# A change to a kernel

A Trainium2 kernel in raw Bass. Each change is traced through the code before it is run; then its result is given, and at the end why.

## The inputs

From the reference program:

~~~python
kernel_name = 'mk_prb_d1_jaxref_r8_a2012c'
_drawn_inputs = setup_inputs
def setup_inputs(seed: int=0):
    np.random.seed(seed)
    _w = jnp.asarray
    def _L0_attn_setup():
        import jax, jax.numpy as jnp
        import numpy as np
        NUM_HEADS = 16
        EPS = 1e-06
        def _phi(x):
            return jax.nn.elu(x) + 1.0
        key = jax.random.key(seed)
        ks = jax.random.split(key, 5)
        B, L, D = (4, 1024, 128)
        scale = 0.02
        return {'x': jax.random.normal(ks[0], (B, L, D), dtype=jnp.float32), 'Wq': jax.random.normal(ks[1], (D, D), dtype=jnp.float32) * scale, 'Wk': jax.random.normal(ks[2], (D, D), dtype=jnp.float32) * scale, 'Wv': jax.random.normal(ks[3], (D, D), dtype=jnp.float32) * scale, 'Wo': jax.random.normal(ks[4], (D, D), dtype=jnp.float32) * scale}
    _L0_attn_in = _L0_attn_setup()
    def _L0_ffn_setup():
        import jax, jax.numpy as jnp
        import numpy as np
        B, S, D, H, O, E, K = (4, 256, 128, 256, 128, 8, 2)
        key = jax.random.key(seed)
        ks = jax.random.split(key, 8)
        x = jax.random.normal(ks[0], (B, S, D), dtype=jnp.float32)
        gate_w = jax.random.uniform(ks[1], (E, D), dtype=jnp.float32, minval=-1, maxval=1) * np.sqrt(6.0 / D)
        gate_b = jnp.zeros((E,), dtype=jnp.float32)
        w1 = jax.random.uniform(ks[2], (E, D, H), dtype=jnp.float32, minval=-1, maxval=1) * np.sqrt(6.0 / D)
        b1 = jnp.zeros((E, H), dtype=jnp.float32)
        w2 = jax.random.uniform(ks[3], (E, H, O), dtype=jnp.float32, minval=-1, maxval=1) * np.sqrt(6.0 / H)
        b2 = jnp.zeros((E, O), dtype=jnp.float32)
        return {'x': x, 'gate_w': gate_w, 'gate_b': gate_b, 'w1': w1, 'b1': b1, 'w2': w2, 'b2': b2}
    _L0_ffn_in = _L0_ffn_setup()
    _d = {'L0_attn_x': _L0_attn_in['x'], 'L0_attn_Wq': _L0_attn_in['Wq'], 'L0_attn_Wk': _L0_attn_in['Wk'], 'L0_attn_Wv': _L0_attn_in['Wv'], 'L0_attn_Wo': _L0_attn_in['Wo'], 'L0_ffn_gate_w': _L0_ffn_in['gate_w'], 'L0_ffn_gate_b': _L0_ffn_in['gate_b'], 'L0_ffn_w1': _L0_ffn_in['w1'], 'L0_ffn_b1': _L0_ffn_in['b1'], 'L0_ffn_w2': _L0_ffn_in['w2'], 'L0_ffn_b2': _L0_ffn_in['b2']}
    _x0 = _d['L0_attn_x']
    _d['L0_attn_x'] = jax.random.normal(jax.random.fold_in(jax.random.key(seed), 1), (8, 256, 128), dtype=_x0.dtype)
    del _x0
    return _d
def setup_inputs(seed=0):
    import zlib
    import numpy as np
    out = dict(_drawn_inputs(seed))
    spreads = {'L0_ffn_gate_b': (0.0, 0.1), 'L0_ffn_b1': (0.0, 0.1), 'L0_ffn_b2': (0.0, 0.1)}
    factors = {'L0_attn_Wq': 8.0, 'L0_attn_Wk': 8.0, 'L0_attn_Wv': 8.0, 'L0_attn_Wo': 8.0}
    for name, (base, spread) in spreads.items():
        noise = np.random.default_rng([zlib.crc32(name.encode()), seed]).standard_normal(out[name].shape)
        drawn = base * np.exp(spread * noise) if base else spread * noise
        out[name] = jnp.asarray(drawn.astype(out[name].dtype))
    for name, factor in factors.items():
        out[name] = (out[name] * factor).astype(out[name].dtype)
    return out
~~~

## The kernel

This version passes the check below. Parts that the changes do not touch are left out, as marked.

~~~python
from contextlib import ExitStack
import numpy as np
import concourse.bass as bass
from concourse import mybir
F32 = mybir.dt.float32
F32R = mybir.dt.float32r
U32 = mybir.dt.uint32
ALU = mybir.AluOpType
ACT = mybir.ActivationFunctionType
AX_X = mybir.AxisListType.X
P = 128
HEADS = 16
TOP = 2
# ... lines 14 to 18 left out
    ident = np.eye(D, dtype=np.float32)
    same_head = (head[:, None] == head[None, :]).astype(np.float32)
    of_head = (head[:, None] == np.arange(HEADS)[None, :]).astype(np.float32)
    ramp = np.broadcast_to(np.arange(8, dtype=np.float32), (D, 8))
    return np.ascontiguousarray(np.concatenate([ident, same_head, of_head, ramp], axis=1))
def linear_attention_with_top2_experts(nc, x, wkvg, wq, wo, gate_b, w1, b1, w2, b2, consts, gates_dram, out):
    B, S, D = x.shape
    E, _, H = w1.shape
    T = B * S // P
    NBLK = T // 4
    BW = 4 * P
    R = S // P
    KC = H // P
    KVG = 2 * D + E
    NV = D + HEADS
    UNITS = E * NBLK
    PAIRS = E // 2
    UPP = 2 * NBLK
# ... lines 37 to 41 left out
    with ExitStack() as ctx:
        def sb(name, shape, dt=F32):
            return ctx.enter_context(nc.sbuf_tensor(name, shape, dt))
        def sem(name):
            return ctx.enter_context(nc.semaphore(name))
        x_tok = sb("x_tok", [P, T, D])
        xn = sb("xn", [P, T, D])
        x_hi = sb("x_hi", [P, T * P], F32R)
        x_lo = sb("x_lo", [P, T * P], F32R)
        cst = sb("cst", [P, D + NV + 8])
        wkvg_f = sb("wkvg_f", [P, KVG])
        wkvg_hi = sb("wkvg_hi", [P, KVG], F32R)
        wkvg_lo = sb("wkvg_lo", [P, KVG], F32R)
        wq_f = sb("wq_f", [P, D])
        wq_hi = sb("wq_hi", [P, D], F32R)
        wq_lo = sb("wq_lo", [P, D], F32R)
        wo_f = sb("wo_f", [P, D])
        gate_bias = sb("gate_bias", [P, E])
        b2_f = sb("b2_f", [P, E])
        w1_f = [sb(f"w1_f{i}", [P, H]) for i in range(2)]
        w2_f = [sb(f"w2_f{i}", [P, KC * D]) for i in range(2)]
        b1_f = [sb(f"b1_f{i}", [P, KC]) for i in range(2)]
        w1_hi = [sb(f"w1_hi{i}", [P, H], F32R) for i in range(2)]
        w1_lo = [sb(f"w1_lo{i}", [P, H], F32R) for i in range(2)]
        w2_hi = [sb(f"w2_hi{i}", [P, KC * D], F32R) for i in range(2)]
        w2_lo = [sb(f"w2_lo{i}", [P, KC * D], F32R) for i in range(2)]
# ... lines 68 to 75 stand in the diff
        vext = sb("vext", [P, T, NV])
        kv = sb("kv", [P, B, NV])
        den = sb("den", [P, T, HEADS])
        rden = sb("rden", [P, T, HEADS])
        att = sb("att", [P, T, D])
        attT = sb("attT", [P, T * P])
        logits = sb("logits", [P, T, E])
        top8 = sb("top8", [P, T, 8])
        idx8 = sb("idx8", [P, T, 8], U32)
        idxf = sb("idxf", [P, T, 8])
        shifted = sb("shifted", [P, T, E])
        expd = sb("expd", [P, T, E])
        expsum = sb("expsum", [P, T])
        rexpsum = sb("rexpsum", [P, T])
        is_first = sb("is_first", [P, T, E])
        is_second = sb("is_second", [P, T, E])
        picked = sb("picked", [P, T, E])
        gated = sb("gated", [P, T, E])
        gates = sb("gates", [P, E, T])
        gatesT = sb("gatesT", [P, P])
        gate_row = [sb(f"gate_row{i}", [P, T * P]) for i in range(2)]
        h_hi = [sb(f"h_hi{i}", [P, KC, BW], F32R) for i in range(2)]
        h_lo = [sb(f"h_lo{i}", [P, KC, BW], F32R) for i in range(2)]
        y = [sb(f"y{i}", [P, BW]) for i in range(4)]
        acc = sb("acc", [P, T * P])
        res = sb("res", [P, T, D])
        ident = cst[:, 0:D]
# ... lines 103 to 115 stand in the diff
        gate_b_in = sem("gate_b_in")
        b1_in = [sem(f"b1_in{i}") for i in range(2)]
        b2_in = sem("b2_in")
        wkvg_in = sem("wkvg_in")
        wq_in = sem("wq_in")
# ... lines 121 to 131 stand in the diff
        xn_pool_done = sem("xn_pool_done")
        xT_done = sem("xT_done")
        xhi_done = sem("xhi_done")
        xlo_done = sem("xlo_done")
# ... lines 136 to 139 left out
        w1_hi_done = sem("w1_hi_done")
        w1_split = sem("w1_split")
        w2_hi_done = sem("w2_hi_done")
        w2_split = sem("w2_split")
        q_done = sem("q_done")
        qneg_done = sem("qneg_done")
        qexp_done = sem("qexp_done")
        qf_done = sem("qf_done")
# ... lines 148 to 150 left out
        v_done = sem("v_done")
        kf_done = sem("kf_done")
        logits_done = sem("logits_done")
        kv_done = sem("kv_done")
        kvmask_done = sem("kvmask_done")
# ... lines 156 to 159 left out
        attT_done = sem("attT_done")
        attT_copied = sem("attT_copied")
        wo_done = sem("wo_done")
        residual_done = sem("residual_done")
        top_done = sem("top_done")
        idx_done = sem("idx_done")
        gate_step = sem("gate_step")
        exp_done = sem("exp_done")
        gates_done = sem("gates_done")
        gatesT_done = sem("gatesT_done")
        gatesT_copied = sem("gatesT_copied")
        gates_out = sem("gates_out")
        gate_row_in = [sem(f"gate_row_in{i}") for i in range(2)]
        l1_done = sem("l1_done")
        relu_done = sem("relu_done")
        hhi_done = sem("hhi_done")
        hlo_done = sem("hlo_done")
# ... lines 177 to 182 stand in the diff
        block = ctx.enter_context(nc.Block())
        def blk_cols(k):
            return slice(k * BW, (k + 1) * BW)
        def past(u, first):
            return not isinstance(u, int) or u >= first
        @block.sync
        def _(sp):
            for k in range(NBLK):
                sp.dma_start(x_tok[:, 4 * k:4 * k + 4, :].rearrange("p (b r) d -> p b r d", r=R),
                             x_view[:, 2 * k:2 * k + 2]).then_inc(x_in[k], 16)
            sp.dma_start(wo_f[:], wo).then_inc(wo_in, 16)
            def load_weights(e, par):
                sp.dma_start(w1_f[par][:], w1_rows[bass.ds(e * D, D), :]).then_inc(w1_in[par], 16)
                sp.dma_start(w2_f[par][:].rearrange("p (c o) -> p c o", c=KC), w2_view[:, bass.ds(e * KC, KC), :]
                             ).then_inc(w2_in[par], 16)
            def load_bias(e, par):
                sp.dma_start(b1_f[par][:], b1[bass.ds(e * P, P), :]).then_inc(b1_in[par], 16)
# ... lines 200 to 202 left out
            sp.wait_ge(gatesT_copied, 1)
            sp.dma_start(gates_dram, gatesT[:]).then_inc(gates_out, 16)
            sp.wait_ge(gates_out, 16)
            def load_gate_row(e, par):
                sp.dma_start(gate_row[par][:].rearrange("p (t c) -> p t c", c=P),
                             gates_dram[bass.ds(e * T, T), :].partition_broadcast(P)
                             ).then_inc(gate_row_in[par], 16)
            load_gate_row(0, 0)
            load_gate_row(1, 1)
            with sp.Fori(1, PAIRS) as p:
# ... lines 213 to 219 stand in the diff
                sp.wait_ge(res_done, k + 1)
                sp.dma_start(out_view[:, 2 * k:2 * k + 2],
                             res[:, 4 * k:4 * k + 4, :].rearrange("p (b r) d -> p b r d", r=R)
                             ).then_inc(out_written, 16)
            sp.wait_ge(out_written, 16 * NBLK)
# ... lines 225 to 232 stand in the diff
                nc.gpsimd.tensor_tensor(xn[:, ts, :], x_tok[:, ts, :], mean_var[:, ts, 0:1].to_broadcast([P, 4, D]),
                                        ALU.subtract).then_inc(centred, 1)
# ... lines 235 to 252 stand in the diff
            for f, hi, lo, arrived, hi_done, split in (
                    (wkvg_f, wkvg_hi, wkvg_lo, wkvg_in, wkvg_hi_done, wkvg_split),
                    (wq_f, wq_hi, wq_lo, wq_in, wq_hi_done, wq_split)):
                pool.wait_ge(arrived, 16)
                nc.gpsimd.tensor_tensor(hi[:], f[:], ones[:, 0:f.shape[1]], ALU.mult).then_inc(hi_done, 1)
# ... lines 258 to 271 stand in the diff
            pool.wait_ge(l2_done, 2 * NBLK)
            split_weights(3, 1, 2)
            for u in range(2 * NBLK, 3 * NBLK):
                accumulate(u, u)
            with pool.Fori(2, PAIRS) as p:
                for par in range(2):
                    pool.wait_ge(l1_done, (2 * p + par - 1) * NBLK * KC)
                    pool.wait_ge(l2_done, (2 * p + par - 1) * NBLK)
# ... lines 280 to 299 stand in the diff
            act.dma_start(cst[:], consts).then_inc(consts_in, 16)
            act.dma_start(wq_f[:], wq).then_inc(wq_in, 16)
# ... lines 302 to 355 stand in the diff
        def mask_kv(dve, k):
            dve.wait_ge(kv_done, k + 1)
            if k == 0:
                dve.wait_ge(consts_in, 16)
            nc.vector.tensor_tensor(kv[:, 2 * k:2 * k + 2, :],
                                    att_ps.rearrange("p (b n) -> p b n", b=2)[:, :, 0:NV],
                                    kv_mask.unsqueeze(1).to_broadcast([P, 2, NV]), ALU.mult
                                    ).then_inc(kvmask_done, 1)
        @block.vector
        def _(dve):
            def statistics(k):
                dve.wait_ge(x_in[k], 16)
                for t in range(4 * k, 4 * k + 4):
                    nc.vector.bn_stats(stats[:, t, :], x_tok[:, t, :]).then_inc(stats_done, 1)
# ... lines 370 to 381 stand in the diff
                dve.wait_ge(kexp_done, b + 1)
# ... lines 383 to 392 stand in the diff
                for t in (2 * b, 2 * b + 1):
                    nc.vector.max(top8[:, t, :], logits[:, t, :]).then_inc(top_done, 1)
                for t in (2 * b, 2 * b + 1):
                    dve.wait_ge(top_done, t + 1)
# ... lines 397 to 458 stand in the diff
                dve.wait_ge(num_done, b + 1)
                nc.vector.tensor_scalar(den[:, ts, :], both[:, :, D:NV], DEN_EPS, None, ALU.add
                                        ).then_inc(den_done, 1)
                dve.wait_ge(den_done, b + 1)
                nc.vector.reciprocal(rden[:, ts, :], den[:, ts, :]).then_inc(rden_done, 1)
                dve.wait_ge(rden_done, b + 1)
                for r in range(2):
                    t = 2 * b + r
                    last = nc.vector.tensor_tensor(
                        att[:, t, :].rearrange("p (h d) -> p h d", h=HEADS),
                        both[:, r, 0:D].rearrange("p (h d) -> p h d", h=HEADS),
                        rden[:, t, :].unsqueeze(2).to_broadcast([P, HEADS, D // HEADS]), ALU.mult)
                    last.then_inc(att_done, 1)
            def add_residual(k):
                dve.wait_ge(wo_done, k + 1)
                cols = x_tok[:, 4 * k:4 * k + 4, :]
                nc.vector.tensor_tensor(cols, cols, att_ps.rearrange("p (t d) -> p t d", t=4), ALU.add
# ... lines 476 to 484 stand in the diff
                par = j // NBLK % 2
# ... lines 486 to 511 stand in the diff
                    if j == 0:
                        gate_output(UPP * p - 1, UPP - 1, 2 * p - 1, p)
                    else:
                        gate_output(UPP * p + (j - 1), j - 1, 2 * p + (j - 1) // NBLK, p + 1)
            def finish(k):
                dve.wait_ge(fin_done, k + 1)
                nc.vector.tensor_tensor(res[:, 4 * k:4 * k + 4, :],
                                        fin_ps[k % 2].rearrange("p (t d) -> p t d", t=4),
# ... lines 520 to 525 stand in the diff
        @block.tensor
        def _(pe):
            def three(out_ap, lhs_hi, lhs_lo, rhs_hi, rhs_lo, start=True, stop=True):
# ... lines 529 to 559 stand in the diff
                    pe.wait_ge(ones_set, 2)
                else:
                    pe.wait_ge(kvmask_done, k)
                for b in range(2):
                    for r in range(2):
                        t = 4 * k + 2 * b + r
                        last = nc.tensor.matmul(att_ps[:, 256 * b:256 * b + NV], kf[:, t, :], vext[:, t, :],
                                                start=(r == 0), stop=(r == 1))
                last.then_inc(kv_done, 1)
            def numerator(b):
                pe.wait_ge(qf_done, b // 2 + 1)
                pe.wait_ge(kvmask_done, b // 2 + 1)
                if b >= 1:
                    pe.wait_ge(att_done, 2 * b)
                for r in range(2):
                    t = 2 * b + r
                    last = nc.tensor.matmul(num_ps[:, r * NV:(r + 1) * NV], qf[:, t * P:(t + 1) * P], kv[:, b, :],
                                            start=True, stop=True)
                last.then_inc(num_done, 1)
            def transpose_att(k):
                pe.wait_ge(att_done, 4 * k + 4)
                if k >= 1:
                    pe.wait_ge(residual_done, k)
                for t in range(4):
                    last = nc.tensor.transpose(att_ps[:, t * P:(t + 1) * P], att[:, 4 * k + t, :], ident)
                last.then_inc(attT_done, 1)
            def project_out(k):
                if k == 0:
                    pe.wait_ge(wo_in, 16)
                pe.wait_ge(attT_copied, k + 1)
                for t in range(4):
                    last = nc.tensor.matmul(att_ps[:, t * P:(t + 1) * P], attT[:, (4 * k + t) * P:(4 * k + t + 1) * P],
                                            wo_f[:], start=True, stop=True)
                last.then_inc(wo_done, 1)
            def first_product(u, j, e):
# ... lines 595 to 654 stand in the diff
                    if j == 0:
                        second_product(UPP * p - 1, UPP - 1, 2 * p - 1)
# ... lines 657 to 663 stand in the diff
                    last = nc.tensor.transpose(fin_ps[k % 2][:, t * P:(t + 1) * P],
                                               acc[:, (4 * k + t) * P:(4 * k + t + 1) * P], ident)
                last.then_inc(fin_done, 1)
            turn_back(0)
            turn_back(1)
            second_product(UNITS - 1, UPP - 1, E - 1)
            turn_back(2)
            turn_back(3)
def kernel(L0_attn_x, L0_attn_Wq, L0_attn_Wk, L0_attn_Wv, L0_attn_Wo, L0_ffn_gate_w, L0_ffn_gate_b,
# ... lines 673 to 676 left out
    E, D, H = L0_ffn_w1.shape
    T = x.shape[0] * x.shape[1] // P
# ... lines 679 to 699 left out
~~~

## The check

Each version is built for the chip and then run in the instruction-level simulator with its race detector on. The run must end, and the outputs must be finite and agree with the reference within bounds. A version can fail by a data race, a semaphore race, a deadlock, NaN or inf, wrong values, a read of memory that it has not written, or a refusal by the build. The simulator fills memory that was never written with NaN and refuses most reads of bytes that still belong to an earlier tile.

## Change 1, to the kernel above

~~~diff
--- before.py
+++ after.py
@@ -68,8 +68,9 @@
         stats = sb("stats", [P, T, 6])
         mean_var = sb("mean_var", [P, T, 2])
         eps = sb("eps", [P, 1])
+        warm = sb("warm", [P, 1])
         ones = sb("ones", [P, KVG])
-        std = sb("std", [P, T])
+        minus_half = sb("minus_half", [P, 4])
         rstd = sb("rstd", [P, T])
         qf = sb("qf", [P, T * P])
         kf = sb("kf", [P, T, D])
@@ -103,13 +104,12 @@
         kv_mask = cst[:, D:D + NV]
         ramp = cst[:, D + NV:D + NV + 8]
         banks = ctx.enter_context(nc.psum_tensor("banks", [P, 8, 512], F32))
-        xT_ps = [banks[:, 0, :], banks[:, 7, :]]
-        q_ps = banks[:, 1, :]
-        kvg_ps = [banks[:, 2:4, :], banks[:, 4:6, :]]
+        h_ps = [banks[:, 0:2, :], banks[:, 2:4, :]]
+        y_ps = [banks[:, 4, :], banks[:, 5, :]]
         att_ps = banks[:, 6, :]
         num_ps = banks[:, 7, :]
-        h_ps = [banks[:, 0:2, :], banks[:, 2:4, :]]
-        y_ps = [banks[:, 4, :], banks[:, 5, :]]
+        kvg_ps = banks[:, 2:4, :]
+        turn_ps = banks[:, 5, :]
         fin_ps = [banks[:, 6, :], banks[:, 7, :]]
         x_in = [sem(f"x_in{k}") for k in range(NBLK)]
         consts_in = sem("consts_in")
@@ -121,11 +121,12 @@
         wo_in = sem("wo_in")
         w1_in = [sem(f"w1_in{i}") for i in range(2)]
         w2_in = [sem(f"w2_in{i}") for i in range(2)]
+        warm_done = sem("warm_done")
         eps_set = sem("eps_set")
         ones_set = sem("ones_set")
         stats_done = sem("stats_done")
         meanvar_done = sem("meanvar_done")
-        std_done = sem("std_done")
+        var_done = sem("var_done")
         rstd_done = sem("rstd_done")
         xn_done = sem("xn_done")
         centred = sem("centred")
@@ -177,6 +178,7 @@
         l2_done = sem("l2_done")
         gated_done = sem("gated_done")
         acc_done = sem("acc_done")
+        last_acc_done = sem("last_acc_done")
         fin_done = sem("fin_done")
         res_done = sem("res_done")
         out_written = sem("out_written")
@@ -213,7 +215,7 @@
                 for par in range(2):
                     sp.wait_ge(w2_split, 2 * p + par - 1)
                     load_weights(2 * p + par, par)
-                    sp.wait_ge(gated_done, (2 * p + par - 1) * NBLK)
+                    sp.wait_ge(acc_done, (2 * p + par - 1) * NBLK)
                     load_bias(2 * p + par, par)
                     load_gate_row(2 * p + par, par)
             for k in range(NBLK):
@@ -225,8 +227,19 @@
         @block.gpsimd
         def _(pool):
             nc.gpsimd.memset(eps[:], LN_EPS).then_inc(eps_set, 1)
+            nc.gpsimd.memset(minus_half[:], -0.5).then_inc(eps_set, 1)
             nc.gpsimd.memset(ones[:], 1.0).then_inc(ones_set, 1)
             nc.gpsimd.memset(vext[:, :, D:NV], 1.0).then_inc(ones_set, 1)
+            def inverse_deviation(k):
+                ts = slice(4 * k, 4 * k + 4)
+                pool.wait_ge(meanvar_done, 4 * k + 4)
+                if k == 0:
+                    pool.wait_ge(eps_set, 2)
+                nc.gpsimd.tensor_tensor(mean_var[:, ts, 1], mean_var[:, ts, 1], eps[:].to_broadcast([P, 4]), ALU.add
+                                        ).then_inc(var_done, 1)
+                pool.wait_ge(var_done, k + 1)
+                nc.gpsimd.tensor_tensor(rstd[:, ts], mean_var[:, ts, 1], minus_half[:], ALU.pow
+                                        ).then_inc(rstd_done, 1)
             def normalise(k):
                 ts = slice(4 * k, 4 * k + 4)
                 pool.wait_ge(rstd_done, k + 1)
@@ -235,18 +248,24 @@
                 pool.wait_ge(centred, k)
                 nc.gpsimd.tensor_tensor(xn[:, ts, :], xn[:, ts, :], rstd[:, ts].unsqueeze(2).to_broadcast([P, 4, D]),
                                         ALU.mult).then_inc(xn_pool_done, 1)
+            def split_one(e, par, rounds, f, hi, lo, arrived, hi_done, split):
+                pool.wait_ge(arrived, 16 * rounds)
+                nc.gpsimd.tensor_tensor(hi[:], f[:], ones[:, 0:f.shape[1]], ALU.mult).then_inc(hi_done, 1)
+                pool.wait_ge(hi_done, e + 1)
+                nc.gpsimd.tensor_tensor(lo[:], f[:], hi[:].bitcast(F32), ALU.subtract).then_inc(split, 1)
+            FIRST_OF = [(w1_f[i], w1_hi[i], w1_lo[i], w1_in[i], w1_hi_done, w1_split) for i in range(2)]
+            SECOND_OF = [(w2_f[i], w2_hi[i], w2_lo[i], w2_in[i], w2_hi_done, w2_split) for i in range(2)]
             def split_weights(e, par, rounds):
-                for f, hi, lo, arrived, hi_done, split in (
-                        (w1_f[par], w1_hi[par], w1_lo[par], w1_in[par], w1_hi_done, w1_split),
-                        (w2_f[par], w2_hi[par], w2_lo[par], w2_in[par], w2_hi_done, w2_split)):
-                    pool.wait_ge(arrived, 16 * rounds)
-                    nc.gpsimd.tensor_tensor(hi[:], f[:], ones[:, 0:f.shape[1]], ALU.mult).then_inc(hi_done, 1)
-                    pool.wait_ge(hi_done, e + 1)
-                    nc.gpsimd.tensor_tensor(lo[:], f[:], hi[:].bitcast(F32), ALU.subtract).then_inc(split, 1)
+                split_one(e, par, rounds, *FIRST_OF[par])
+                split_one(e, par, rounds, *SECOND_OF[par])
+            def gate_first(blk):
+                pool.wait_ge(gated_done, blk + 1)
+                pool.wait_ge(gate_row_in[0], 16)
+                cols = acc[:, blk_cols(blk)]
+                nc.gpsimd.tensor_tensor(cols, cols, gate_row[0][:, blk_cols(blk)], ALU.mult).then_inc(acc_done, 1)
             def accumulate(u, j):
                 pool.wait_ge(gated_done, u + 1)
-                if past(u, 2 * NBLK):
-                    pool.wait_ge(acc_done, u - 2 * NBLK + 1)
+                pool.wait_ge(acc_done, u - NBLK + 1)
                 cols = acc[:, blk_cols(j % NBLK)]
                 nc.gpsimd.tensor_tensor(cols, cols, y[j % 4][:], ALU.add).then_inc(acc_done, 1)
             pool.wait_ge(ones_set, 2)
@@ -258,14 +277,21 @@
                 pool.wait_ge(hi_done, 1)
                 nc.gpsimd.tensor_tensor(lo[:], f[:], hi[:].bitcast(F32), ALU.subtract).then_inc(split, 1)
                 if f is wkvg_f:
+                    inverse_deviation(0)
+                    inverse_deviation(1)
                     normalise(1)
-            normalise(2)
+                    split_one(0, 0, 1, *FIRST_OF[0])
+                    inverse_deviation(2)
+                    normalise(2)
+            split_one(0, 0, 1, *SECOND_OF[0])
+            inverse_deviation(3)
             normalise(3)
-            split_weights(0, 0, 1)
             split_weights(1, 1, 1)
             pool.wait_ge(l1_done, NBLK * KC)
             pool.wait_ge(l2_done, NBLK)
             split_weights(2, 0, 2)
+            for u in range(NBLK):
+                gate_first(u)
             for u in range(NBLK, 2 * NBLK):
                 accumulate(u, u)
             pool.wait_ge(l1_done, 2 * NBLK * KC)
@@ -280,20 +306,21 @@
                     split_weights(2 * p + par, par, p + 1)
                     for j in range(NBLK):
                         accumulate((2 * p + par - 1) * NBLK + j, j)
-            for u in range(UNITS - NBLK, UNITS):
+            for u in range(UNITS - NBLK, UNITS - 1):
                 accumulate(u, u)
         def act_relu_and_hi(act, u, j, rounds):
             i = j % 2
+            h = h_ps[i if past(u, NBLK) else 0]
             if j % NBLK == 0:
                 act.wait_ge(b1_in[j // NBLK % 2], 16 * rounds)
             for c in range(KC):
                 act.wait_ge(l1_done, u * KC + c + 1)
-                nc.scalar.activation(h_ps[i][:, c, :], h_ps[i][:, c, :], ACT.Relu,
+                nc.scalar.activation(h[:, c, :], h[:, c, :], ACT.Relu,
                                      bias=b1_f[j // NBLK % 2][:, c:c + 1]).then_inc(relu_done, 1)
                 act.wait_ge(relu_done, u * KC + c + 1)
                 if past(u, 2):
                     act.wait_ge(l2_done, u - 1)
-                nc.scalar.copy(h_hi[i][:, c, :], h_ps[i][:, c, :]).then_inc(hhi_done, 1)
+                nc.scalar.copy(h_hi[i][:, c, :], h[:, c, :]).then_inc(hhi_done, 1)
         @block.scalar
         def _(act):
             act.dma_start(wkvg_f[:], wkvg).then_inc(wkvg_in, 16)
@@ -302,54 +329,59 @@
             act.dma_start(gate_bias[:], gate_b.partition_broadcast(P)).then_inc(gate_b_in, 16)
             act.dma_start(b2_f[:], b2).then_inc(b2_in, 16)
             act.wait_ge(eps_set, 1)
-            def deviation(k):
-                act.wait_ge(meanvar_done, 4 * k + 4)
-                nc.scalar.activation(std[:, 4 * k:4 * k + 4], mean_var[:, 4 * k:4 * k + 4, 1], ACT.Sqrt,
-                                     bias=eps[:, 0:1]).then_inc(std_done, 1)
+            nc.scalar.activation(warm[:], eps[:], ACT.Exp).then_inc(warm_done, 1)
             def hi_of_x(k):
                 act.wait_ge(xT_done, k + 1)
-                nc.scalar.copy(x_hi[:, blk_cols(k)], xT_ps[k % 2]).then_inc(xhi_done, 1)
+                nc.scalar.copy(x_hi[:, blk_cols(k)], turn_ps).then_inc(xhi_done, 1)
             def exp_k_and_v(b):
                 ts = slice(2 * b, 2 * b + 2)
                 act.wait_ge(kvg_done, b + 1)
-                nc.scalar.activation(kf[:, ts, :], kvg_ps[b % 2][:, :, 0:D], ACT.Relu, scale=-1.0
+                nc.scalar.activation(kf[:, ts, :], kvg_ps[:, :, 0:D], ACT.Relu, scale=-1.0
                                      ).then_inc(kneg_done, 1)
-                nc.scalar.copy(vext[:, ts, 0:D], kvg_ps[b % 2][:, :, D:2 * D]).then_inc(v_done, 1)
+                nc.scalar.copy(vext[:, ts, 0:D], kvg_ps[:, :, D:2 * D]).then_inc(v_done, 1)
                 act.wait_ge(kneg_done, b + 1)
                 nc.scalar.activation(kf[:, ts, :], kf[:, ts, :], ACT.Exp, scale=-1.0).then_inc(kexp_done, 1)
             def exp_q(k):
                 act.wait_ge(q_done, k + 1)
-                nc.scalar.activation(qf[:, blk_cols(k)], q_ps, ACT.Relu, scale=-1.0).then_inc(qneg_done, 1)
+                nc.scalar.activation(qf[:, blk_cols(k)], turn_ps, ACT.Relu, scale=-1.0).then_inc(qneg_done, 1)
                 act.wait_ge(qneg_done, k + 1)
                 nc.scalar.activation(qf[:, blk_cols(k)], qf[:, blk_cols(k)], ACT.Exp, scale=-1.0
                                      ).then_inc(qexp_done, 1)
-            deviation(0)
-            deviation(1)
+            def copy_att(k):
+                act.wait_ge(attT_done, k + 1)
+                nc.scalar.copy(attT[:, blk_cols(k)], att_ps).then_inc(attT_copied, 1)
             hi_of_x(0)
-            deviation(2)
+            exp_k_and_v(0)
             hi_of_x(1)
-            deviation(3)
-            exp_k_and_v(0)
             exp_k_and_v(1)
-            hi_of_x(2)
+            act_relu_and_hi(act, 0, 0, 1)
             exp_q(0)
             exp_k_and_v(2)
+            hi_of_x(2)
             exp_k_and_v(3)
+            act_relu_and_hi(act, 1, 1, 1)
+            exp_q(1)
+            exp_k_and_v(4)
             hi_of_x(3)
-            exp_q(1)
-            for b in range(4, B):
-                exp_k_and_v(b)
+            exp_k_and_v(5)
+            act_relu_and_hi(act, 2, 2, 1)
+            exp_k_and_v(6)
+            exp_k_and_v(7)
             exp_q(2)
             act.wait_ge(gate_step, 1)
             nc.scalar.activation(expd[:], shifted[:], ACT.Exp).then_inc(exp_done, 1)
+            copy_att(0)
+            act_relu_and_hi(act, 3, 3, 1)
             exp_q(3)
             act.wait_ge(gatesT_done, 1)
-            nc.scalar.copy(gatesT[:], y_ps[0][:, 0:P]).then_inc(gatesT_copied, 1)
-            for u in range(UPP):
-                act_relu_and_hi(act, u, u, 1)
-                if u % 2 == 0:
-                    act.wait_ge(attT_done, u // 2 + 1)
-                    nc.scalar.copy(attT[:, blk_cols(u // 2)], att_ps).then_inc(attT_copied, 1)
+            nc.scalar.copy(gatesT[:], turn_ps[:, 0:P]).then_inc(gatesT_copied, 1)
+            copy_att(1)
+            act_relu_and_hi(act, 4, 4, 1)
+            act_relu_and_hi(act, 5, 5, 1)
+            copy_att(2)
+            act_relu_and_hi(act, 6, 6, 1)
+            act_relu_and_hi(act, 7, 7, 1)
+            copy_att(3)
             with act.Fori(1, PAIRS) as p:
                 for j in range(UPP):
                     act_relu_and_hi(act, UPP * p + j, j, p + 1)
@@ -370,12 +402,9 @@
                 for t in range(4 * k, 4 * k + 4):
                     dve.wait_ge(stats_done, t + 1)
                     nc.vector.bn_aggr(mean_var[:, t, :], stats[:, t, :]).then_inc(meanvar_done, 1)
-            def inverse_deviation(k):
-                dve.wait_ge(std_done, k + 1)
-                nc.vector.reciprocal(rstd[:, 4 * k:4 * k + 4], std[:, 4 * k:4 * k + 4]).then_inc(rstd_done, 1)
             def lo_of_x(k):
                 dve.wait_ge(xhi_done, k + 1)
-                nc.vector.tensor_tensor(x_lo[:, blk_cols(k)], xT_ps[k % 2], x_hi[:, blk_cols(k)].bitcast(F32),
+                nc.vector.tensor_tensor(x_lo[:, blk_cols(k)], turn_ps, x_hi[:, blk_cols(k)].bitcast(F32),
                                         ALU.subtract).then_inc(xlo_done, 1)
             def finish_k(b):
                 ts = slice(2 * b, 2 * b + 2)
@@ -383,10 +412,10 @@
                 dve.wait_ge(v_done, b + 1)
                 if b == 0:
                     dve.wait_ge(gate_b_in, 16)
-                nc.vector.tensor_tensor(logits[:, ts, :], kvg_ps[b % 2][:, :, 2 * D:KVG],
+                nc.vector.tensor_tensor(logits[:, ts, :], kvg_ps[:, :, 2 * D:KVG],
                                         gate_bias[:].unsqueeze(1).to_broadcast([P, 2, E]), ALU.add
                                         ).then_inc(logits_done, 1)
-                nc.vector.scalar_tensor_tensor(out=kf[:, ts, :], in0=kvg_ps[b % 2][:, :, 0:D], scalar=0.0,
+                nc.vector.scalar_tensor_tensor(out=kf[:, ts, :], in0=kvg_ps[:, :, 0:D], scalar=0.0,
                                                in1=kf[:, ts, :], op0=ALU.max, op1=ALU.add
                                                ).then_inc(kf_done, 1)
                 dve.wait_ge(logits_done, b + 1)
@@ -397,62 +426,9 @@
                     nc.vector.max_index(idx8[:, t, :], top8[:, t, :], logits[:, t, :]).then_inc(idx_done, 1)
             def finish_q(k):
                 dve.wait_ge(qexp_done, k + 1)
-                nc.vector.scalar_tensor_tensor(out=qf[:, blk_cols(k)], in0=q_ps, scalar=0.0,
+                nc.vector.scalar_tensor_tensor(out=qf[:, blk_cols(k)], in0=turn_ps, scalar=0.0,
                                                in1=qf[:, blk_cols(k)], op0=ALU.max, op1=ALU.add
                                                ).then_inc(qf_done, 1)
-            statistics(0)
-            statistics(1)
-            inverse_deviation(0)
-            dve.wait_ge(rstd_done, 1)
-            for t in range(4):
-                nc.vector.tensor_scalar(xn[:, t, :], x_tok[:, t, :], mean_var[:, t, 0:1], rstd[:, t:t + 1],
-                                        ALU.subtract, ALU.mult).then_inc(xn_done, 1)
-            inverse_deviation(1)
-            statistics(2)
-            inverse_deviation(2)
-            lo_of_x(0)
-            statistics(3)
-            inverse_deviation(3)
-            lo_of_x(1)
-            finish_k(0)
-            finish_k(1)
-            lo_of_x(2)
-            finish_q(0)
-            finish_k(2)
-            finish_k(3)
-            lo_of_x(3)
-            mask_kv(dve, 0)
-            finish_q(1)
-            finish_k(4)
-            finish_k(5)
-            mask_kv(dve, 1)
-            finish_k(6)
-            finish_k(7)
-            dve.wait_ge(top_done, T)
-            nc.vector.tensor_tensor(shifted[:], logits[:], top8[:, :, 0:1].to_broadcast([P, T, E]),
-                                    ALU.subtract).then_inc(gate_step, 1)
-            finish_q(2)
-            dve.wait_ge(idx_done, T)
-            nc.vector.tensor_copy(idxf[:, :, 0:TOP], idx8[:, :, 0:TOP]).then_inc(gate_step, 1)
-            dve.wait_ge(exp_done, 1)
-            nc.vector.reduce_sum(expsum[:], expd[:], AX_X).then_inc(gate_step, 1)
-            dve.wait_ge(gate_step, 2)
-            all_ramp = ramp.unsqueeze(1).to_broadcast([P, T, E])
-            dve.wait_ge(consts_in, 16)
-            nc.vector.tensor_tensor(is_first[:], all_ramp, idxf[:, :, 0:1].to_broadcast([P, T, E]),
-                                    ALU.is_equal).then_inc(gate_step, 1)
-            nc.vector.tensor_tensor(is_second[:], all_ramp, idxf[:, :, 1:2].to_broadcast([P, T, E]),
-                                    ALU.is_equal).then_inc(gate_step, 1)
-            dve.wait_ge(gate_step, 3)
-            nc.vector.reciprocal(rexpsum[:], expsum[:]).then_inc(gate_step, 1)
-            dve.wait_ge(gate_step, 5)
-            nc.vector.tensor_tensor(picked[:], is_first[:], is_second[:], ALU.add).then_inc(gate_step, 1)
-            dve.wait_ge(gate_step, 6)
-            nc.vector.tensor_tensor(gated[:], expd[:], rexpsum[:].unsqueeze(2).to_broadcast([P, T, E]),
-                                    ALU.mult).then_inc(gate_step, 1)
-            dve.wait_ge(gate_step, 8)
-            nc.vector.tensor_tensor(gates[:].rearrange("p e t -> p t e"), gated[:], picked[:], ALU.mult
-                                    ).then_inc(gates_done, 1)
             def divide(b):
                 ts = slice(2 * b, 2 * b + 2)
                 both = num_ps[:, 0:2 * NV].rearrange("p (r n) -> p r n", r=2)
@@ -476,9 +452,10 @@
                                         ).then_inc(residual_done, 1)
             def lo_of_h(u, j):
                 i = j % 2
+                h = h_ps[i if past(u, NBLK) else 0]
                 for c in range(KC):
                     dve.wait_ge(hhi_done, u * KC + c + 1)
-                    nc.vector.tensor_tensor(h_lo[i][:, c, :], h_ps[i][:, c, :], h_hi[i][:, c, :].bitcast(F32),
+                    nc.vector.tensor_tensor(h_lo[i][:, c, :], h[:, c, :], h_hi[i][:, c, :].bitcast(F32),
                                             ALU.subtract).then_inc(hlo_done, 1)
             def gate_output(u, j, e, rounds):
                 blk = j % NBLK
@@ -486,26 +463,101 @@
                 dve.wait_ge(l2_done, u + 1)
                 if blk == 0:
                     dve.wait_ge(gate_row_in[par], rounds * 16)
-                first = isinstance(u, int) and u < NBLK
                 if past(u, 2 * NBLK):
-                    dve.wait_ge(acc_done, u - 2 * NBLK + 1)
-                dst = acc[:, blk_cols(blk)] if first else y[j % 4][:]
-                nc.vector.scalar_tensor_tensor(out=dst, in0=y_ps[j % 2], scalar=b2_f[:, bass.ds(e, 1)],
+                    dve.wait_ge(acc_done, u - NBLK + 1)
+                nc.vector.scalar_tensor_tensor(out=y[j % 4][:], in0=y_ps[j % 2], scalar=b2_f[:, bass.ds(e, 1)],
                                                in1=gate_row[par][:, blk_cols(blk)], op0=ALU.add, op1=ALU.mult
                                                ).then_inc(gated_done, 1)
+            def normalise_first():
+                dve.wait_ge(rstd_done, 1)
+                for t in range(4):
+                    nc.vector.tensor_scalar(xn[:, t, :], x_tok[:, t, :], mean_var[:, t, 0:1], rstd[:, t:t + 1],
+                                            ALU.subtract, ALU.mult).then_inc(xn_done, 1)
+            def shift_logits():
+                dve.wait_ge(top_done, T)
+                nc.vector.tensor_tensor(shifted[:], logits[:], top8[:, :, 0:1].to_broadcast([P, T, E]),
+                                        ALU.subtract).then_inc(gate_step, 1)
+            def gate_values():
+                dve.wait_ge(idx_done, T)
+                nc.vector.tensor_copy(idxf[:, :, 0:TOP], idx8[:, :, 0:TOP]).then_inc(gate_step, 1)
+                dve.wait_ge(exp_done, 1)
+                nc.vector.reduce_sum(expsum[:], expd[:], AX_X).then_inc(gate_step, 1)
+                all_ramp = ramp.unsqueeze(1).to_broadcast([P, T, E])
+                dve.wait_ge(gate_step, 2)
+                nc.vector.tensor_tensor(is_first[:], all_ramp, idxf[:, :, 0:1].to_broadcast([P, T, E]),
+                                        ALU.is_equal).then_inc(gate_step, 1)
+                nc.vector.tensor_tensor(is_second[:], all_ramp, idxf[:, :, 1:2].to_broadcast([P, T, E]),
+                                        ALU.is_equal).then_inc(gate_step, 1)
+                dve.wait_ge(gate_step, 3)
+                nc.vector.reciprocal(rexpsum[:], expsum[:]).then_inc(gate_step, 1)
+                dve.wait_ge(gate_step, 5)
+                nc.vector.tensor_tensor(picked[:], is_first[:], is_second[:], ALU.add).then_inc(gate_step, 1)
+                dve.wait_ge(gate_step, 6)
+                nc.vector.tensor_tensor(gated[:], expd[:], rexpsum[:].unsqueeze(2).to_broadcast([P, T, E]),
+                                        ALU.mult).then_inc(gate_step, 1)
+                dve.wait_ge(gate_step, 8)
+                nc.vector.tensor_tensor(gates[:].rearrange("p e t -> p t e"), gated[:], picked[:], ALU.mult
+                                        ).then_inc(gates_done, 1)
+            def first_output(u):
+                dve.wait_ge(l2_done, u + 1)
+                if u == 0:
+                    dve.wait_ge(b2_in, 16)
+                nc.vector.tensor_scalar(acc[:, blk_cols(u)], y_ps[0], b2_f[:, 0:1], None, ALU.add
+                                        ).then_inc(gated_done, 1)
+            statistics(0)
+            statistics(1)
+            normalise_first()
+            statistics(2)
+            lo_of_x(0)
+            statistics(3)
+            finish_k(0)
+            lo_of_x(1)
+            finish_k(1)
+            lo_of_h(0, 0)
+            finish_q(0)
+            finish_k(2)
+            lo_of_x(2)
+            first_output(0)
+            finish_k(3)
+            mask_kv(dve, 0)
+            lo_of_h(1, 1)
+            finish_q(1)
+            finish_k(4)
+            lo_of_x(3)
+            divide(0)
+            first_output(1)
+            finish_k(5)
+            mask_kv(dve, 1)
+            lo_of_h(2, 2)
+            finish_k(6)
+            divide(1)
+            finish_k(7)
+            shift_logits()
+            finish_q(2)
+            gate_values()
+            first_output(2)
+            lo_of_h(3, 3)
             mask_kv(dve, 2)
+            divide(2)
             finish_q(3)
+            add_residual(0)
+            first_output(3)
             mask_kv(dve, 3)
-            divide(0)
-            dve.wait_ge(b2_in, 16)
-            for u in range(UPP):
-                if u + 1 < B:
-                    divide(u + 1)
-                lo_of_h(u, u)
-                if u % 2 == 1:
-                    add_residual(u // 2)
-                if u >= 1:
-                    gate_output(u - 1, u - 1, (u - 1) // NBLK, 1)
+            divide(3)
+            divide(4)
+            lo_of_h(4, 4)
+            add_residual(1)
+            divide(5)
+            lo_of_h(5, 5)
+            gate_output(4, 4, 1, 1)
+            divide(6)
+            lo_of_h(6, 6)
+            add_residual(2)
+            gate_output(5, 5, 1, 1)
+            divide(7)
+            lo_of_h(7, 7)
+            gate_output(6, 6, 1, 1)
+            add_residual(3)
             with dve.Fori(1, PAIRS) as p:
                 for j in range(UPP):
                     lo_of_h(UPP * p + j, j)
@@ -520,6 +572,10 @@
                                         x_tok[:, 4 * k:4 * k + 4, :], ALU.add).then_inc(res_done, 1)
             finish(0)
             gate_output(UNITS - 1, UPP - 1, E - 1, PAIRS)
+            dve.wait_ge(gated_done, UNITS)
+            dve.wait_ge(acc_done, UNITS - NBLK)
+            cols = acc[:, blk_cols(NBLK - 1)]
+            nc.vector.tensor_tensor(cols, cols, y[3][:], ALU.add).then_inc(last_acc_done, 1)
             finish(1)
             finish(2)
             finish(3)
@@ -529,31 +585,30 @@
                 nc.tensor.matmul(out_ap, lhs_hi, rhs_hi, start=start, stop=False)
                 nc.tensor.matmul(out_ap, lhs_hi, rhs_lo, start=False, stop=False)
                 return nc.tensor.matmul(out_ap, lhs_lo, rhs_hi, start=False, stop=stop)
-            def transpose_x(k):
+            def transpose_x(k, free, count):
                 if k == 0:
                     pe.wait_ge(consts_in, 16)
                 pe.wait_ge(xn_done, 4) if k == 0 else pe.wait_ge(xn_pool_done, k)
-                if k >= 2:
-                    pe.wait_ge(xlo_done, k - 1)
+                if count:
+                    pe.wait_ge(free, count)
                 for t in range(4):
-                    last = nc.tensor.transpose(xT_ps[k % 2][:, t * P:(t + 1) * P], xn[:, 4 * k + t, :], ident)
+                    last = nc.tensor.transpose(turn_ps[:, t * P:(t + 1) * P], xn[:, 4 * k + t, :], ident)
                 last.then_inc(xT_done, 1)
             def project_kvg(b):
                 if b == 0:
                     pe.wait_ge(wkvg_split, 1)
                 pe.wait_ge(xlo_done, b // 2 + 1)
-                if b >= 2:
-                    pe.wait_ge(kf_done, b - 1)
+                if b >= 1:
+                    pe.wait_ge(kf_done, b)
                 for r in range(2):
                     cols = slice((2 * b + r) * P, (2 * b + r + 1) * P)
-                    last = three(kvg_ps[b % 2][:, r, 0:KVG], x_hi[:, cols], x_lo[:, cols], wkvg_hi[:], wkvg_lo[:])
+                    last = three(kvg_ps[:, r, 0:KVG], x_hi[:, cols], x_lo[:, cols], wkvg_hi[:], wkvg_lo[:])
                 last.then_inc(kvg_done, 1)
-            def project_q(k):
+            def project_q(k, free, count):
                 if k == 0:
                     pe.wait_ge(wq_split, 1)
-                else:
-                    pe.wait_ge(qf_done, k)
-                three(q_ps, wq_hi[:], wq_lo[:], x_hi[:, blk_cols(k)], x_lo[:, blk_cols(k)]).then_inc(q_done, 1)
+                pe.wait_ge(free, count)
+                three(turn_ps, wq_hi[:], wq_lo[:], x_hi[:, blk_cols(k)], x_lo[:, blk_cols(k)]).then_inc(q_done, 1)
             def keys_values(k):
                 pe.wait_ge(kf_done, 2 * k + 2)
                 if k == 0:
@@ -595,60 +650,87 @@
                 par, blk, i = j // NBLK % 2, j % NBLK, j % 2
                 if blk == 0:
                     pe.wait_ge(w1_split, e + 1)
-                if past(u, 2):
+                h = h_ps[i if past(u, NBLK) else 0]
+                if past(u, NBLK + 2):
                     pe.wait_ge(hlo_done, (u - 1) * KC)
+                elif u == NBLK + 1:
+                    pe.wait_ge(kf_done, B)
+                elif u:
+                    pe.wait_ge(hlo_done, u * KC)
                 for c in range(KC):
                     w = slice(c * P, (c + 1) * P)
-                    three(h_ps[i][:, c, :], w1_hi[par][:, w], w1_lo[par][:, w],
+                    three(h[:, c, :], w1_hi[par][:, w], w1_lo[par][:, w],
                           x_hi[:, blk_cols(blk)], x_lo[:, blk_cols(blk)]).then_inc(l1_done, 1)
             def second_product(u, j, e):
                 par, blk, i = j // NBLK % 2, j % NBLK, j % 2
                 if blk == 0:
                     pe.wait_ge(w2_split, e + 1)
-                if past(u, 2):
+                if past(u, NBLK + 2):
                     pe.wait_ge(gated_done, u - 1)
+                elif u == NBLK + 1:
+                    pe.wait_ge(gatesT_copied, 1)
+                elif u:
+                    pe.wait_ge(gated_done, u)
                 for c in range(KC):
                     w = slice(c * D, (c + 1) * D)
                     pe.wait_ge(hlo_done, u * KC + c + 1)
-                    last = three(y_ps[i], w2_hi[par][:, w], w2_lo[par][:, w], h_hi[i][:, c, :], h_lo[i][:, c, :],
+                    last = three(y_ps[i if past(u, NBLK) else 0], w2_hi[par][:, w], w2_lo[par][:, w], h_hi[i][:, c, :], h_lo[i][:, c, :],
                                  start=(c == 0), stop=(c == KC - 1))
                 last.then_inc(l2_done, 1)
-            transpose_x(0)
-            transpose_x(1)
+            transpose_x(0, xlo_done, 0)
             project_kvg(0)
+            transpose_x(1, xlo_done, 1)
             project_kvg(1)
-            transpose_x(2)
-            project_q(0)
+            first_product(0, 0, 0)
+            project_q(0, xlo_done, 2)
             project_kvg(2)
+            transpose_x(2, qf_done, 1)
+            second_product(0, 0, 0)
             project_kvg(3)
-            transpose_x(3)
             keys_values(0)
-            project_q(1)
+            first_product(1, 1, 0)
+            project_q(1, xlo_done, 3)
             project_kvg(4)
+            transpose_x(3, qf_done, 2)
+            numerator(0)
+            second_product(1, 1, 0)
             project_kvg(5)
             keys_values(1)
+            first_product(2, 2, 0)
             project_kvg(6)
+            numerator(1)
             project_kvg(7)
-            project_q(2)
+            project_q(2, xlo_done, 4)
+            transpose_att(0)
+            second_product(2, 2, 0)
+            first_product(3, 3, 0)
             keys_values(2)
-            project_q(3)
+            numerator(2)
+            project_q(3, qf_done, 3)
+            project_out(0)
+            second_product(3, 3, 0)
             pe.wait_ge(gates_done, 1)
-            pe.wait_ge(kf_done, B)
-            nc.tensor.transpose(y_ps[0][:, 0:P], gates[:].rearrange("p e t -> p (e t)"), ident).then_inc(gatesT_done, 1)
+            pe.wait_ge(qf_done, 4)
+            nc.tensor.transpose(turn_ps[:, 0:P], gates[:].rearrange("p e t -> p (e t)"), ident).then_inc(gatesT_done, 1)
             keys_values(3)
-            numerator(0)
-            numerator(1)
-            pe.wait_ge(gatesT_copied, 1)
-            for u in range(UPP):
-                first_product(u, u, u // NBLK)
-                if u % 2 == 0:
-                    transpose_att(u // 2)
-                else:
-                    project_out(u // 2)
-                if u >= 1:
-                    second_product(u - 1, u - 1, (u - 1) // NBLK)
-                if u + 2 < B:
-                    numerator(u + 2)
+            numerator(3)
+            transpose_att(1)
+            numerator(4)
+            first_product(4, 4, 1)
+            project_out(1)
+            numerator(5)
+            first_product(5, 5, 1)
+            transpose_att(2)
+            second_product(4, 4, 1)
+            numerator(6)
+            first_product(6, 6, 1)
+            project_out(2)
+            second_product(5, 5, 1)
+            numerator(7)
+            first_product(7, 7, 1)
+            transpose_att(3)
+            second_product(6, 6, 1)
+            project_out(3)
             with pe.Fori(1, PAIRS) as p:
                 for j in range(UPP):
                     first_product(UPP * p + j, j, 2 * p + j // NBLK)
@@ -657,7 +739,10 @@
                     else:
                         second_product(UPP * p + (j - 1), j - 1, 2 * p + (j - 1) // NBLK)
             def turn_back(k):
-                pe.wait_ge(acc_done, UNITS - 2 * NBLK + k + 1)
+                if k < NBLK - 1:
+                    pe.wait_ge(acc_done, UNITS - NBLK + k + 1)
+                else:
+                    pe.wait_ge(last_acc_done, 1)
                 if k >= 2:
                     pe.wait_ge(res_done, k - 1)
                 for t in range(4):
~~~

### Trace

1. Hunks in order.
 - `std` becomes `warm` and `minus_half`.
 - PSUM aliases: h_ps banks 0-1 and 2-3, y_ps 4 and 5, att_ps 6, num_ps 7, kvg_ps 2-3 (now single), turn_ps 5 (replaces xT_ps and q_ps), fin_ps 6 and 7.
 - Semaphores `warm_done`, `var_done` and `last_acc_done` are added and `std_done` removed.
 - sync: the bias and gate-row reload waits on `acc_done`.
 - pool: gains `inverse_deviation` by pow, `split_one` and `gate_first`, and has a new order. The last unit's accumulate leaves it.
 - scalar: warm Exp, `copy_att`, new order, h bank 0 for u<4.
 - vector: `first_output`, `gate_values`, new order, final add of y[3].
 - tensor: `free, count` arguments, new waits and a new interleaving. `turn_back(3)` waits on `last_acc_done`.

2. Constants: T=16, NBLK=4, BW=512, KC=2, E=8, UNITS=32, UPP=8, NV=144, KVG=264.

3. SBUF: `warm` and `minus_half` add 20 bytes and `std` frees 64. Each kvg row takes 264 fp32 of a 512-fp32 bank, which fits.

4. Pool operands: `tensor_tensor(... ALU.pow)` reads mean_var and minus_half, both in SBUF. The variance add waits `eps_set, 2` and the pow waits `var_done, k + 1`, so producers are ordered. The Trainium skill does not say whether pow is accepted there; no printed line refuses it. The scalar engine's `eps_set, 1` is met by the first memset on the pool queue, that of eps. Both increments come from that one queue.

5. Is bank 5 handed over safely? PE order is T0, T1 (xlo 1), Q0 (xlo 2), T2 (qf 1), Q1 (xlo 3), T3 (qf 2), Q2 (xlo 4), Q3 (qf 3), gates transpose (qf 4), then y_ps[1] at u=5 after `gatesT_copied, 1`. Each lo_of_x follows xhi_done, and each finish_q follows qexp_done, so both readers of every tenant are covered.

6. Banks 2-3: kvg(b) waits kf_done b, and finish_k(b) follows kexp and v, with the logits read before the kf read on the vector queue. u=5 is the first h_ps[1] user and waits `kf_done, B`. Banks 0-1: u=1..4 wait `hlo_done, u*KC` (2, 4, 6, 8). Bank 4: u=1..4 wait `gated_done, u`. These hold.

7. Accumulator: gate_first gives acc_done 1..4 and accumulate(u) reaches u+1. gate_output(8) reuses y[0] after acc_done 5, which is unit 4's add. sync at p=1, par=0 waits acc_done 4. Those four implement gate_first on gate_row[0], and they follow the gated and l2 chain, so b1 slot 0 is free too. Pool ends at 31. turn_back(2) needs 28+2+1=31, and the last add waits gated 32 and acc 28 (unit 27, the same block 3). Counts agree.

8. Bank 6 now has its two uses interleaved. Earlier, all four keys_values came before any transpose_att. The new PE order is kv0, kv1, transpose_att(0), second_product(2), first_product(3), kv2, numerator(2), project_q(3), project_out(0), second_product(3), gates transpose, kv3, numerator(3), transpose_att(1). Which wait guards each change of tenant?

9. kv1 to transpose_att(0): it waits `att_done, 4`, raised by divide(1). The vector queue runs mask_kv(1), lo_of_h(2), finish_k(6), divide(1), and it is a strict FIFO, so kv1 has been read. This handover holds.

10. transpose_att(0) to kv2: the reader of the transpose is ACT's `nc.scalar.copy(attT[:, blk_cols(k)], att_ps)` for k=0, signalled by attT_copied 1. keys_values(2) waits `kf_done` 6 and `kvmask_done` 2. Between the two on PE, second_product(2) waits gated_done 2 (first_output(1)) and hlo_done 5 and 6 (lo_of_h(2)), and first_product(3) waits w1-side values already met and hlo_done 6. Does any of these follow copy_att(0)? On ACT, copy_att(0) comes after relu 2, exp_k_and_v(6) and (7), exp_q(2) and the expd Exp. The signals PE waits for come from relu 2 or earlier. finish_k(5) gives kf 6 and mask_kv(1) gives kvmask 2, both older. So nothing orders the ACT read of bank 6, columns 0..511, before kv2's matmuls into columns 0..143 and 256..399.

11. How real is the overlap? ACT cannot start copy_att(0) until `gate_step, 1`, raised by shift_logits after finish_k(7), and after the Exp of expd. PE meanwhile has only second_product(2) and first_product(3) to issue after the transposes. kv2 can therefore land before or during the copy, so attT block 0 can receive key-value sums. The PSUM page also makes same bank and quadrant access by two engines at once a collision.

12. kv2 to project_out(0): mask_kv(2) is kv2's reader and raises kvmask_done 3. PE then waits kvmask 2 and att_done 4 in numerator(2), qf_done 3 in project_q(3), and attT_copied 1 and wo_in in project_out(0). On the vector queue mask_kv(2) stands after finish_q(2), gate_values, first_output(2) and lo_of_h(3). qf 3 is from finish_q(2), before it. attT_copied 1 is from ACT before relu 3, also before it. A second unordered pair: PE overwrites all 512 columns while DVE may still read kv2.

13. project_out(0) to kv3: its reader is add_residual(0), residual_done 1. PE waits hlo 8 and gated 3, gates_done, qf_done 4, kf 8 and kvmask 3. finish_q(3) sits just before add_residual(0) on DVE, so qf 4 does not cover it. A third pair. transpose_att(1) waits `residual_done, 1` and att_done 8 (divide(3), after mask_kv(3)), so that later handover is ordered.

14. Could a deadlock come before this? DVE walks finish_k(0), lo_of_x(1), finish_k(1), lo_of_h(0), finish_q(0), finish_k(2), lo_of_x(2), and PE and ACT supply each in compatible order. T3 and hi_of_x(3) precede lo_of_x(3). num0 precedes divide(0), num1 comes after kvg6 with att_done 2 met, and kvg7 needs kf 7 from finish_k(6), before divide(1). gate_values gets its Exp before copy_att(0). kv2 precedes DVE's mask_kv(2), so no cycle is met up to the overlap. Later, kv3 precedes mask_kv(3), and transpose_att(1) follows divide(3).

15. Weighing: counts, slots and the other banks hold. Bank 6 has three tenant changes that no wait orders, the first being kv2's matmuls against ACT's copy of the block 0 transpose. Wrong values would follow from the same cause, but the race detector should name the missing ordering first. Forecast: a data race in PSUM bank 6.

Verdict before the run: it fails with a data race (chance of passing: 4 in 100).

### Result

The version failed with a data race.

~~~text
PsumBankConflict: PSUM bank conflict (core 0): Activation READ(banks) and the earlier PE WRITE(banks) both use PSUM bank 6, partitions 0-31, and nothing orders them: the earlier instruction is PE instruction #135 and engine Activation is only synchronized with PE instructions through #119.
Prior Instruction I-1360 :  PE Matmult out=[dt.float32@banks_set+3328:[[4096, 128], [1, 144]]] in=[dt.float32@vext_set+1584:[[2304, 128], [1, 144]], dt.float32@kf_set+1408:[[2048, 128], [1, 128]]] start_tensor_calc=False stop_tensor_calc=True tile_size=(128, 128) tile_position=(0, 0)  update:S[kv_done]++1
Current Instruction I-473 : ACT TensorCopy wait:S[attT_done]>=1 out=[dt.float32@attT_set:[[2048, 128], [1, 512]]] in=[dt.float32@banks_set+3072:[[4096, 128], [1, 512]]]  update:S[attT_copied]++1
~~~

## Trying a fix

Step 10 found it: I-1360 is `keys_values(2)` (`vext_set+1584` is t=11), I-473 is `copy_att(0)`. PE needs `attT_copied` 1 before it. The pairs of steps 12 and 13 need `kvmask_done` 3 before `project_out(0)` and `residual_done` 1 before `keys_values(3)`.

~~~diff
--- before.py
+++ after.py
@@ -705,7 +705,9 @@
             second_product(2, 2, 0)
             first_product(3, 3, 0)
+            pe.wait_ge(attT_copied, 1)
             keys_values(2)
             numerator(2)
             project_q(3, qf_done, 3)
+            pe.wait_ge(kvmask_done, 3)
             project_out(0)
             second_product(3, 3, 0)
@@ -713,4 +715,5 @@
             pe.wait_ge(qf_done, 4)
             nc.tensor.transpose(turn_ps[:, 0:P], gates[:].rearrange("p e t -> p (e t)"), ident).then_inc(gatesT_done, 1)
+            pe.wait_ge(residual_done, 1)
             keys_values(3)
             numerator(3)
~~~

Each wait puts the last reader of bank 6 before the next writer. The new risk is a deadlock. `copy_att(0)` needs only PE work up to `transpose_att(0)`; `mask_kv(2)` follows `lo_of_h(3, 3)`, fed by `first_product(3, 3, 0)`; `add_residual(0)` follows `finish_q(3)`, fed by `project_q(3, qf_done, 3)`. All of that PE work is issued before the matching wait. Later handovers and the accumulator counts recount correctly. A fault in a left-out line or hidden elsewhere remains possible. Chance of passing: 88 in 100.

The patched version passed the check.

The run confirms that with the three waits no race or deadlock is left in the simulator; the patched version was not run on a chip. The message bears out only the wait on `attT_copied`. The waits on `kvmask_done` and `residual_done` rest on the code and were not tested alone. The patch cures the fault and keeps the new order. It gives up the overlap of each of the three writers with the reader before it. The waits could also stand inside `keys_values` and `project_out`.

## Why change 1 failed

By the Trainium skill's page on PSUM, two engines may not use one bank and quadrant unordered. In the original kernel all four `keys_values` preceded any `transpose_att`, and `att_done` 4 came after `mask_kv(dve, 3)` on the vector queue.

A chip would be harmed: the code lets sums overwrite an unread transpose, and the page gives wrong reads and an error for a same-bank collision.

The trace in hindsight. The forecast was right, and step 10 decided it. One slip there: "first_product(3) waits w1-side values already met". With j=3, blk is 3, and `w1_split` is awaited only under `if blk == 0`, so that call has no w1 wait; its only wait is `hlo_done` 6. The conclusion is unaffected.

The further pairs of steps 12 and 13 hold on a recount, though the message names neither; the patched version orders both. Step 4's doubt about `ALU.pow` on Pool is settled for build and simulator, since the patched version leaves it alone. Step 14's claim of no earlier deadlock fits the result.

To carry over. When a reordering interleaves two uses of one PSUM bank that used to be separate phases, take each change of tenant and find a wait on the writing engine that follows the previous tenant's last reader; an ordering that only the old issue order supplied may be gone.
